# A change to a kernel

A Trainium2 kernel in raw Bass. Each change is traced through the code before it is run; then its result is given, and at the end why.

## The inputs

From the reference program:

~~~python
kernel_name = 'mk_cond_seq_d4_seqx_r4_77bd22'
~~~

The reference program's inputs, by name, type and shape:

~~~text
x: float32 [32, 256, 288]
cond_1152: float32 [32, 288]
L0_cond_w_mod: float32 [288, 1728]
L0_cond_b_mod: float32 [1728]
L0_cond_w_qkv: float32 [288, 864]
L0_cond_b_qkv: float32 [864]
L0_cond_g_q: float32 [18]
L0_cond_g_k: float32 [18]
L0_cond_w_proj: float32 [288, 288]
L0_cond_b_proj: float32 [288]
L0_cond_w1: float32 [288, 1152]
L0_cond_b1: float32 [1152]
L0_cond_w2: float32 [1152, 288]
L0_cond_b2: float32 [288]
L1_cond_qkv_w: float32 [288, 864]
L1_cond_qkv_b: float32 [864]
L1_cond_out_w: float32 [288, 288]
L1_cond_out_b: float32 [288]
L1_cond_w1: float32 [288, 1152]
L1_cond_b1: float32 [1152]
L1_cond_w2: float32 [1152, 288]
L1_cond_b2: float32 [288]
L1_cond_ada_w: float32 [288, 1728]
L1_cond_ada_b: float32 [1728]
L2_cond_w_qkv: float32 [288, 864]
L2_cond_b_qkv: float32 [864]
L2_cond_w_proj: float32 [288, 288]
L2_cond_b_proj: float32 [288]
L2_cond_qn_g: float32 [18]
L2_cond_qn_b: float32 [18]
L2_cond_kn_g: float32 [18]
L2_cond_kn_b: float32 [18]
L2_cond_w1: float32 [288, 1152]
L2_cond_b1: float32 [1152]
L2_cond_w2: float32 [1152, 288]
L2_cond_b2: float32 [288]
L2_cond_w_ada: float32 [288, 1728]
L2_cond_b_ada: float32 [1728]
L3_cond_P: float32 [288, 64]
L3_cond_W: float32 [2016, 288]
L3_cond_b: float32 [2016]
~~~

## The kernel

This version passes the check below. Parts that the changes do not touch are left out, as marked.

~~~python
from contextlib import ExitStack
import numpy as np
import concourse.bass as bass
from concourse import mybir
F32 = mybir.dt.float32
F32R = mybir.dt.float32r
I32 = mybir.dt.int32
ALU = mybir.AluOpType
ACT = mybir.ActivationFunctionType
AX = mybir.AxisListType
B, T, D = 32, 256, 288
H, HD = 16, 18
F = 4 * D
LAYERS = 3
P = 128
NT = T // P
# ... lines 17 to 31 stand in the diff
    r_e=16, r_T=2, r_x=2, r_z=1, r_zs=1, r_y=1, r_ys=1, r_o=2, r_x3=2,
)
def upto(name, run, k):
    return run * PER_RUN[name] + k
def build(nc, t):
    with ExitStack() as ctx:
        def sb(name, shape, dt=F32, at=ctx):
            return at.enter_context(nc.sbuf_tensor(name, shape, dt))
        def ps(name, shape):
            return ctx.enter_context(nc.psum_tensor(name, shape, F32))
        def sem(name):
            return ctx.enter_context(nc.semaphore(name))
        s = {name: sem(name) for name in PER_RUN}
        def wait(eng, name, run, k):
            value = upto(name, run, k)
            if not (isinstance(value, int) and value <= 0):
                eng.wait_ge(s[name], value)
        S = ps("S", [P, 4, 512])
        ABANK = [ps("A0", [P, 512]), ps("A1", [P, 512])]
        MBANK = [ps("M0", [P, 512]), ps("M1", [P, 512])]
        ident = sb("ident", [P, P])
# ... lines 53 to 60 left out
        wqkv = [sb(f"wqkv_{h}", [KP, KC, 3 * D], F32R) for h in ("hi", "lo")]
        wo = [sb(f"wo_{h}", [KP, KC, D], F32R) for h in ("hi", "lo")]
        w1 = [sb(f"w1_{h}", [KP, KC, F], F32R) for h in ("hi", "lo")]
        w2 = [sb(f"w2_{h}", [P, FM, D], F32R) for h in ("hi", "lo")]
        bqkv = sb("bqkv", [P, 3 * D])
        gam = sb("gam", [P, 2 * HD])
        bet = sb("bet", [P, 2 * HD])
# ... lines 68 to 75 left out
        amod = sb("amod", [KP, 6])
        oraw = sb("oraw", [P, 4, T])
# ... lines 78 to 90 stand in the diff
        on = flat[:, 4 * NT * D:5 * NT * D].rearrange("p (t d) -> p t d", t=NT)
# ... lines 92 to 98 stand in the diff
        veA = sb("veA", [P, NT])
        sm = sb("sm", [P, 64])
        nv = sb("nv", [P, 64])
        na = sb("na", [P, 64])
        ny = sb("ny", [P, 64])
        rden = sb("rden", [P, NT, H])
# ... lines 105 to 134 left out
        set_done = sem("set_done")
# ... lines 136 to 149 left out
        V_RING = 2
# ... lines 151 to 154 left out
        def load_m(sp, layer, cs):
            for c in cs:
                ap, rows, cols, _ = m_chunks(layer)[c]
                if c >= V_RING:
                    sp.wait_ge(v_lo, layer * NCH + c - V_RING + 1)
                to = vst[c % V_RING][0:rows, 0:cols]
                if len(ap.shape) == 3:
                    to = to.rearrange("p (k n) -> p k n", k=ap.shape[1])
# ... lines 163 to 169 left out
        def high_m(act, layer, cs):
            for c in cs:
                _, rows, cols, to = m_chunks(layer)[c]
                act.wait_ge(v_in[c % V_RING], 16 * (layer * NCH // V_RING + c // V_RING + 1))
                act.activation(to[0], vst[c % V_RING][0:rows, 0:cols], ACT.Identity).then_inc(v_hi, 1)
        def low_m(pool, layer, cs):
            for c in cs:
                _, rows, cols, to = m_chunks(layer)[c]
# ... lines 178 to 185 left out
        def center(dve, columns, rows):
            by_head = columns.rearrange("p (h d) -> p h d", d=HD)
# ... lines 188 to 204 left out
        for layer in range(LAYERS):
# ... lines 206 to 209 left out
            rot = layer == LAYERS - 1
            eps = QK_EPS[layer]
            early = (0,) if eps is None else (0, 1)
            w = t[layer]
            def qk_run(n):
# ... lines 215 to 221 stand in the diff
                slot(None, None, first)
                slot(first, None, first + 1)
                slot(first + 1, first, first + 2)
                with eng.Fori(start, last - 1) as n:
# ... lines 226 to 235 left out
            with ExitStack() as lc:
                block = lc.enter_context(nc.Block())
                @block.sync
                def _(sp):
# ... lines 240 to 278 left out
                    for to, ap in parameter_loads:
                        sp.dma_start(to, ap).then_inc(p_in, 16)
                    load_m(sp, layer, range(V_RING))
                    slots(sp, slot)
                    sp.wait_ge(s["m_out"], upto("m_out", last, 0))
# ... lines 284 to 295 stand in the diff
                    def M_mod(n):
                        wait(pool, "m_xf", n, 0)
                        pool.tensor_copy(mmod[:, :], modT[:, layer, 6:12, bass.ds(n - first, 1)].rearrange("p c b -> p (c b)")).then_inc(s["m_mod"], 1)
                    def A_rstd(n):
# ... lines 300 to 302 left out
                        pool.tensor_scalar(veA[:, :], mvA[:, :, 1], 1.0, 1e-6, ALU.mult, ALU.add).then_inc(s["a_ve"], 1)
# ... lines 304 to 378 left out
                def _(act):
# ... lines 380 to 382 left out
                    def M_xf(n):
                        wait(act, "m_mod", n, 1)
                        wait(act, "m_hl", n, 0)
                        for c in range(KC):
                            if c != 1:
                                wait(act, "m_xT", n, c // 2 + 1)
                            act.activation(xf2[:, c, :], MBANK[c // 2][0:KP, (c % 2) * T:(c % 2 + 1) * T], ACT.Identity,
                                           bias=mmod[:, c:c + 1], scale=mmod[:, 3 + c:4 + c]).then_inc(s["m_xf"], 1)
                    def M_gelu(n, f):
                        wait(act, "m_h", n, f + 1)
                        if f == 0:
                            wait(act, "m_xl", n, 1)
                        if f >= 2:
                            wait(act, "m_hl", n, f - 1)
                        for i in range(min(2, FM - 2 * f)):
                            op = act.activation(hf[:, f % 2, i * T:(i + 1) * T], MBANK[f % 2][:, i * T:(i + 1) * T],
                                                ACT.Gelu if rot else ACT.Gelu_apprx_tanh, bias=b1T[:, 2 * f + i:2 * f + i + 1])
                        op.then_inc(s["m_hf"], 1)
# ... lines 401 to 442 stand in the diff
                        wait(act, "a_nT", n, 2)
                        act.activation(oh[:, 2, :], ABANK[1][0:KP, 0:T], ACT.Identity).then_inc(s["a_oh"], 1)
                    def R_x(n):
                        b = n - first
                        wait(act, "r_T", b, 1)
                        act.activation(xf2[:, 0:2, :].rearrange("p m c -> p (m c)"), MBANK[1][0:KP, :], ACT.Identity).then_inc(s["r_x"], 1)
                        wait(act, "r_T", b, 2)
                        act.activation(xf2[:, 2, :], MBANK[0][0:KP, 0:T], ACT.Identity).then_inc(s["r_x"], 1)
                    def R_z(n):
                        wait(act, "r_z", n - first, 1)
                        act.activation(zT[:, :], MBANK[1][0:ROT, 0:T], ACT.Identity).then_inc(s["r_zs"], 1)
                    def R_y(n):
                        wait(act, "r_y", n - first, 1)
                        act.activation(yT[:, :], MBANK[0][0:ROT, 0:T], ACT.Identity).then_inc(s["r_ys"], 1)
                    def slot(a, m, p):
                        if a is not None and m is None:
                            high_m(act, layer, range(KC))
                        if a is not None and eps is not None:
# ... lines 461 to 463 left out
                        if m is not None:
                            M_xf(m)
# ... lines 466 to 497 stand in the diff
                        elif rot and m is not None:
                            R_x(m)
                            R_z(m)
                            R_y(m)
                        if a is not None and m is None:
                            high_m(act, layer, (NCH - 1,))
                        if a is not None:
                            load_table(a, 1, ACT.Gelu if rot else ACT.Gelu_apprx_tanh)
                            A_ohi(a)
                    slots(act, slot)
# ... lines 508 to 514 stand in the diff
                    def own(op):
                        op.then_inc(dve_step, 1)
                        state["k"] += 1
                        dve.wait_ge(dve_step, state["from"] + state["k"])
# ... lines 519 to 555 left out
                    def A_xf(n, c):
# ... lines 557 to 561 left out
                        dve.tensor_scalar(xf[:, c, :], MBANK[1][0:KP, (c % 2) * T:(c % 2 + 1) * T], amod[:, 3 + c:4 + c],
                                          amod[:, c:c + 1], ALU.mult, ALU.add).then_inc(s["a_xf"], 1)
                    def A_xl(n):
                        wait(dve, "a_qkv", n, 0)
                        wait(dve, "a_xh", n, 1)
                        dve.tensor_tensor(xl[:, :, :], xf, xh[:, :, :].bitcast(F32), ALU.subtract).then_inc(s["a_xl"], 1)
                    def M_xl(n):
                        wait(dve, "m_h", n, 0)
                        wait(dve, "m_xh", n, 3)
                        dve.tensor_tensor(xl2[:, :, :], xf2, xh2[:, :, :].bitcast(F32), ALU.subtract).then_inc(s["m_xl"], 1)
# ... lines 572 to 583 stand in the diff
                    def A_heads_sum(n):
                        wait(dve, "a_sq", qk_run(n), 1)
                        own(dve.tensor_reduce(nv[:, :], sq.rearrange("p (g d) -> p g d", d=HD), AX.X, ALU.add))
                    def A_heads_rstd(n):
                        own(dve.tensor_scalar(nv[:, :], nv[:, :], 1.0 / HD, eps, ALU.mult, ALU.add))
                        own(dve.tensor_scalar(ny[:, :].bitcast(I32), nv[:, :].bitcast(I32), 1, None, ALU.logical_shift_right))
                        own(dve.tensor_scalar(ny[:, :].bitcast(I32), ny[:, :].bitcast(I32), -1.0, float(NEWTON_MAGIC), ALU.mult, ALU.add))
                        for _ in range(3):
                            own(dve.scalar_tensor_tensor(out=na[:, :], in0=ny[:, :], scalar=-0.5, in1=ny[:, :], op0=ALU.mult, op1=ALU.mult))
# ... lines 593 to 633 stand in the diff
                        dve.tensor_tensor(hl[:, 2 * f:2 * f + m, :].rearrange("p m c -> p (m c)"), hf[:, f % 2, 0:m * T],
                                          hh[:, 2 * f:2 * f + m, :].rearrange("p m c -> p (m c)").bitcast(F32),
                                          ALU.subtract).then_inc(s["m_hl"], 1)
                    def A_max(n, p):
                        wait(dve, "a_S", n, p + 1)
                        if p == 0:
                            wait(dve, "a_nm", n, 0)
                        r = 2 * (p % 2)
# ... lines 642 to 656 stand in the diff
                        wait(dve, "a_pv", n, 2 * i + 2)
                        dve.tensor_copy(oraw[:, 2 * i:2 * i + 2, :].rearrange("p m c -> p (m c)"), ABANK[i][:, :]).then_inc(s["a_o"], 1)
                    def A_out(n):
                        for i in range(NT):
                            wait(dve, "a_oT", n, i + 1)
                            op = dve.reciprocal(rden[:, i, :], ABANK[i][:, :].rearrange("p (h d) -> p h d", h=H)[:, :, 0])
                        own(op)
                        for i in range(NT):
                            v = ABANK[i][:, :].rearrange("p (h d) -> p h d", h=H)
                            dve.tensor_tensor(on[:, i, :].rearrange("p (h d) -> p h d", h=H), v[:, :, 1:1 + HD],
                                              rden[:, i, :].unsqueeze(2).broadcast_to([P, H, HD]), ALU.mult).then_inc(s["a_on"], 1)
# ... lines 668 to 672 left out
                        dve.tensor_tensor(ol[:, 2, :], ABANK[1][0:KP, 0:T], oh[:, 2, :].bitcast(F32), ALU.subtract).then_inc(s["a_ol"], 1)
# ... lines 674 to 699 left out
                    def slot(a, m, p):
# ... lines 701 to 706 left out
                        state["from"] = base + opened * STEPS_P + run_a * STEPS_A + run_m * STEPS_M
# ... lines 708 to 710 left out
                        if m is not None:
# ... lines 712 to 718 stand in the diff
                                dve.wait_ge(v_lo, NCH * (layer + 1))
                            M_norm(m)
                        if a is not None:
                            A_qkv(a, (3, 4))
                            if eps is not None:
                                A_heads_sum(a)
# ... lines 725 to 732 stand in the diff
                            wait(dve, "a_pr", last, 0)
                            low_a(dve, layer + 1)
                        if m is not None:
# ... lines 736 to 764 stand in the diff
                            low_a(dve, layer)
                        if m is not None and rot:
# ... lines 767 to 796 left out
                def _(pe):
# ... lines 798 to 810 left out
                    def A_turn(n, m, part):
                        if part == 0:
                            wait(pe, "a_xn", n, 2)
                            if m is not None:
                                wait(pe, "m_x2", m, 1)
                        else:
                            wait(pe, "a_xf", n, 2)
                        for c in ((0, 1), (2,))[part]:
                            for i in range(NT):
                                op = pe.transpose(MBANK[1][0:KP, (c % 2) * T + i * P:(c % 2) * T + (i + 1) * P],
                                                  xn[:, i, c * KP:(c + 1) * KP], ident[:, :])
                        op.then_inc(s["a_xT"], 1)
                    def A_qkv(n, fills):
                        if fills[0] == 0:
                            wait(pe, "a_xl", n, 1)
                        for f in fills:
                            i, part = (f // 2, f % 2) if f < 4 else (f - 4, 2)
                            if f == 0:
                                wait(pe, "a_ex", n, -1)
                            elif f == 2:
                                wait(pe, "a_ex", n, 0)
                            elif f >= 4:
                                wait(pe, "a_qkvd", n, f - 3)
# ... lines 834 to 908 stand in the diff
                            if i == 0:
                                wait(pe, "a_o", n, 2)
                            for j in range(4):
                                op = pe.transpose(ABANK[i][:, j * P:(j + 1) * P], oraw[:, j, i * P:(i + 1) * P], ident[:, :])
                            op.then_inc(s["a_oT"], 1)
                    def A_turn_n(n):
                        wait(pe, "a_on", n, 2)
                        turn3(on, ABANK, "a_nT", n)
                    def A_proj(n):
                        wait(pe, "a_ol", n, 2)
# ... lines 919 to 974 left out
                    def R_turn(n, p=None):
                        wait(pe, "m_x2", n, 2)
                        if p is not None:
                            wait(pe, "a_xf", p, 3)
                        turn3(xo, MBANK[::-1], "r_T", n)
                    def R_z(n):
                        wait(pe, "r_x", n - first, 2)
                        for k in range(KC):
                            op = pe.matmul(MBANK[1][0:ROT, 0:T], U[:, k, :], xf2[:, k, :], start=(k == 0), stop=(k == KC - 1))
                        op.then_inc(s["r_z"], 1)
                    def R_y(n):
                        wait(pe, "r_zs", n - first, 1)
                        wait(pe, "r_e", n - first, 16)
                        constant_wait(pe)
                        pe.matmul(MBANK[0][0:ROT, 0:T], eb[:, :], zT[:, :], start=True, stop=True).then_inc(s["r_y"], 1)
# ... lines 990 to 993 left out
                    def slot(a, m, p):
                        def down(i, lo, hi):
                            if m is not None and hi > lo:
                                M_down(m, i, lo, hi)
# ... lines 998 to 1024 left out
                        if eps is not None:
                            here = 18 if rot else 12
                            down(0, 0, here)
                            fills = [lambda f=f: down(0, here + (27 - here) * f // 5, here + (27 - here) * (f + 1) // 5) for f in range(5)]
                            if rot:
                                down(1, 0, 9)
                        elif m is not None:
                            fills = [lambda f=f: M_up(m, f) for f in range(2, 5)] + [lambda: down(0, 0, 12), lambda: down(0, 12, 27)]
# ... lines 1033 to 1092 stand in the diff
    HB = B // 2
    with ExitStack() as ctx:
        def sb(name, shape, dt=F32):
            return ctx.enter_context(nc.sbuf_tensor(name, shape, dt))
# ... lines 1097 to 1102 left out
        WJ = 16
# ... lines 1104 to 1115 left out
        after = sb("after", [P, ROT])
# ... lines 1117 to 1183 left out
        def _(pool):
            made = [0]
            def own(op):
                op.then_inc(const, 1)
                made[0] += 1
                pool.wait_ge(const, made[0])
            def keep(tile, rows, op, value, step=1, tilestep=-1):
                view = tile[rows[0]:rows[1], :]
                own(pool.affine_select(out=view, in_=view, compare_op=op, fill=value, base=0,
                                       pattern=[[tilestep, view.shape[1]]], channel_multiplier=step))
# ... lines 1194 to 1245 left out
        def _(dve):
# ... lines 1247 to 1249 left out
            def basis_step(j):
                count = [0]
                def own(op):
                    op.then_inc(g_step, 1)
                    count[0] += 1
                    dve.wait_ge(g_step, j * GS + count[0])
# ... lines 1256 to 1293 left out
            for c in range(NJ):
# ... lines 1295 to 1297 left out
                for h in range(2):
                    to = Bm[h * ROT:(h + 1) * ROT, :, c * WJ:(c + 1) * WJ]
                    at = A4[c % 4][h * ROT:(h + 1) * ROT, :].rearrange("p (j b) -> p b j", b=B)[:, h * HB:(h + 1) * HB, :]
# ... lines 1301 to 1303 left out
                part = Bm[:, :, c * WJ:(c + 1) * WJ]
# ... lines 1305 to 1345 left out
        def _(pe):
# ... lines 1347 to 1380 left out
            def products(left_e, left_f, columns):
                work = [(x, part, lhs, b) for x, part, lhs in ((Em, 0, left_e), (Fm, 2, left_f)) for b in range(HB)]
                for at, (x, part, lhs, b) in enumerate(work):
# ... lines 1384 to 1386 left out
                    for h in range(2):
                        rows = slice(h * ROT, (h + 1) * ROT)
                        bank = part + b * ROT // 512
                        to = b * ROT % 512
# ... lines 1391 to 1411 left out
def kernel(**inputs):
# ... lines 1413 to 1425 left out
    for i, names in enumerate(_LAYER):
        p = f"L{i}_cond_"
        t[i] = {}
        for k, name in names.items():
# ... lines 1430 to 1432 left out
            elif k == "bmod":
                parts = a.reshape(6, KC, KP)
# ... lines 1435 to 1442 left out
    at = np.zeros((ROT, ROT), np.int64)
    at[iu, ju] = at[ju, iu] = np.arange(iu.size)
# ... lines 1445 to 1451 left out
~~~

## The check

Each version is built for the chip and then run in the instruction-level simulator with its race detector on. The run must end, and the outputs must be finite and agree with the reference within bounds. A version can fail by a data race, a semaphore race, a deadlock, NaN or inf, wrong values, a read of memory that it has not written, or a refusal by the build. The simulator fills memory that was never written with NaN and refuses most reads of bytes that still belong to an earlier tile. The race detector takes semaphore waits and drains, with what follows from them, as order. Queue order serves between TensorE's matmuls and transposes, except in the row-tile case below; on another engine it does not order a compute instruction's write after an earlier compute instruction's read, whatever the distance. It also counts as data races, when nothing orders them, two engines on one PSUM bank and 32-partition quadrant, reads included; two matmuls from different row tiles of one tiling mode into one bank and quadrant; and two Pool instructions in which different Q7 cores both read or both write the same 16 partitions, the cores being counted from each operand's start partition. A wait on an engine's compute instruction covers its earlier compute instructions. Most reads of SBUF or PSUM bytes last written under another tensor's name are refused, padding included.

## Change 1, to the kernel above

~~~diff
--- before.py
+++ after.py
@@ -17,15 +17,16 @@
 KC, KP = 3, 96
 FM = F // P
 PAIRS = H // 2
-SLOT = 64
+SLOT = 32
+QUADS = H // 4
 ROT = 64
 SQUARINGS, TAYLOR = 9, 6
 NEWTON_MAGIC = 0x5F3759DF
 QK_EPS = (1e-6, None, 1e-5)
 PER_RUN = dict(
     a_x=16, a_g=16, a_st=1, a_ve=1, a_rs=1, a_xn=2, a_xT=2, a_xf=3, a_xh=1, a_xl=1, a_qkv=6, a_qkvd=6,
-    a_sq=1, a_nrm=1, a_qs=1, a_qh=1, a_kh=2, a_kl=1, a_T=8, a_qT=4, a_kT=4, a_S=16, a_mx=8,
-    a_nm=1, a_T2=4, a_q2a=2, a_q2d=2, a_ex=8, a_pv=4, a_o=2, a_oT=2, a_on=2, a_nT=2, a_oh=2, a_ol=2,
+    a_sq=1, a_nrm=1, a_T=4, a_qhi=2, a_khi=2, a_qlo=2, a_klo=2, a_S=12, a_mx=8,
+    a_nm=1, a_nmT=1, a_nmc=1, a_ex=8, a_pv=4, a_o=2, a_oT=2, a_on=2, a_nT=2, a_oh=2, a_ol=2,
     a_pr=2, a_prd=2, a_gb=1, a_xa=1, a_x1=2, a_warm=2,
     m_g=16, m_bn=2, m_st=1, m_ve=1, m_rs=1, m_xn=2, m_gb=1, m_xb=1, m_xT=2, m_xf=3, m_xh=3, m_xl=1, m_h=5,
     m_hf=5, m_hh=5, m_hl=5, m_y=2, m_x2=2, m_out=16, m_mod=1, a_mod=1,
@@ -78,13 +79,17 @@
         xf = oraw[0:KP, 0:3, :]
         xh = sb("xh", [KP, KC, T], F32R)
         xl = sb("xl", [KP, KC, T], F32R)
-        qs = sb("qs", [P, NT, H, SLOT], F32R)
-        ks = sb("ks", [P, NT, H, SLOT], F32R)
+        qs = sb("qs", [P, NT, H, SLOT])
+        ks = sb("ks", [P, NT, H, SLOT])
         V = sb("V", [P, NT, H, 32])
-        qT = sb("qT", [P, PAIRS, T], F32R)
-        oh, ol = (qT[0:KP, KC * i:KC * i + KC, :] for i in range(2))
-        kT = sb("kT", [P, PAIRS, T], F32R)
-        pT = sb("pT", [P, 4, 2, 512])
+        qT = sb("qT", [P, 2, QUADS, T], F32R)
+        kT = sb("kT", [P, 2, QUADS, T], F32R)
+        oh, ol = (qT[0:KP, i, 0:KC, :] for i in range(2))
+        nm4 = sb("nm4", [P, NT, 4, SLOT])
+        nmT = sb("nmT", [P, T], F32R)
+        pickf = sb("pickf", [P, QUADS, P])
+        pick = sb("pick", [P, QUADS, P], F32R)
+        pT = sb("pT", [P, 2, 4, 512])
         flat = pT[:, :, :, :].rearrange("p s a c -> p (s a c)")
         qk = flat[:, 0:NT * 2 * D].rearrange("p (t c) -> p t c", t=NT)
         sq = flat[:, NT * 2 * D:2 * NT * 2 * D]
@@ -92,7 +97,6 @@
         arrive = ([flat[0:KP, 3 * D * k:3 * D * (k + 1)] for k in range(KC)]
                   + [flat[0:KP, 9 * D:10 * D], xa[0:KP, 0, :], xa[0:KP, 1, :]])
         mx = sb("mx", [P, PAIRS, 2, NT])
-        nmx = sb("nmx", [P, PAIRS, 2, NT])
         stA = sb("stA", [P, NT, 6])
         mvA = sb("mvA", [P, NT, 2])
         rsA = sb("rsA", [P, NT])
@@ -215,7 +219,7 @@
                 return n - B if layer == 2 else n
             def wait_normed(eng, n):
                 if eps is None:
-                    wait(eng, "a_qkvd", n, 6)
+                    wait(eng, "a_qkvd", n, 4)
                 else:
                     wait(eng, "a_nrm", qk_run(n), 1)
             def slots(eng, slot):
@@ -284,12 +288,19 @@
                 @block.gpsimd
                 def _(pool):
                     def constants():
-                        pool.memset(qs[:, :, :, :].bitcast(F32), 0.0).then_inc(set_done, 1)
-                        pool.memset(ks[:, :, :, :].bitcast(F32), 0.0).then_inc(set_done, 1)
+                        pool.memset(qs[:, :, :, :], 0.0).then_inc(set_done, 1)
+                        pool.memset(ks[:, :, :, :], 0.0).then_inc(set_done, 1)
                         pool.memset(V[:, :, :, :], 0.0).then_inc(set_done, 1)
-                        pool.wait_ge(set_done, 3)
-                        pool.memset(ks[:, :, :, 0:2].bitcast(F32), 1.0).then_inc(set_done, 1)
+                        pool.memset(nm4[:, :, :, :], 0.0).then_inc(set_done, 1)
+                        pool.memset(pickf[:, :, :], 0.0).then_inc(set_done, 1)
+                        pool.wait_ge(set_done, 5)
                         pool.memset(V[:, :, :, 0:1], 1.0).then_inc(set_done, 1)
+                        for r in range(4):
+                            pool.wait_ge(set_done, 6 + r)
+                            pool.affine_select(out=pickf[:, :, :], in_=pickf[:, :, :], compare_op=ALU.not_equal, fill=1.0, base=-(SLOT + 1) * r,
+                                               pattern=[[-4, QUADS], [0, P]], channel_multiplier=1).then_inc(set_done, 1)
+                        pool.wait_ge(set_done, 10)
+                        pool.tensor_scalar(pick[:, :, :], pickf[:, :, :], 1.0, 0.0, ALU.mult, ALU.add).then_inc(set_done, 1)
                     def A_mod(n, layer, first):
                         wait(pool, "a_xf", n, 0)
                         pool.tensor_copy(amod[:, :], modT[:, layer, 0:6, bass.ds(n - first, 1)].rearrange("p c b -> p (c b)")).then_inc(s["a_mod"], 1)
@@ -401,42 +412,25 @@
                     def A_square(n):
                         wait(act, "a_qkvd", n, 4)
                         act.activation(sq, qk.rearrange("p t c -> p (t c)"), ACT.Square).then_inc(s["a_sq"], 1)
-                    def A_hi(n):
-                        wait(act, "a_T", n, 0)
-                        wait_normed(act, n)
-                        for i in range(NT):
-                            kv = qk[:, i, D:2 * D].rearrange("p (h d) -> p h d", h=H)
-                            op = act.activation(ks[:, i, :, 2:2 + HD], kv, ACT.Identity)
-                        op.then_inc(s["a_kh"], 1)
-                        wait(act, "a_T2", n, 0)
-                        for i in range(NT):
-                            qv = qk[:, i, 0:D].rearrange("p (h d) -> p h d", h=H)
-                            op = act.activation(qs[:, i, :, 2 + HD:2 + 2 * HD], qv, ACT.Identity)
-                        op.then_inc(s["a_qh"], 1)
-                        for i in range(NT):
-                            kv = qk[:, i, D:2 * D].rearrange("p (h d) -> p h d", h=H)
-                            op = act.activation(ks[:, i, :, 2 + 2 * HD:2 + 3 * HD], kv, ACT.Identity)
-                        op.then_inc(s["a_kh"], 1)
-                    def A_turned(n, f):
+                    def A_hi(n, f):
                         if f == 0:
                             wait(act, "a_S", n, 0)
                             wait(act, "a_pr", n, 0)
                         wait(act, "a_T", n, 2 * f + 1)
-                        act.activation(qT[:, 2 * f:2 * f + 2, :].rearrange("p m c -> p (m c)"), ABANK[0][:, :], ACT.Identity).then_inc(s["a_qT"], 1)
+                        act.activation(qT[:, 0, 2 * f:2 * f + 2, :].rearrange("p m c -> p (m c)"), ABANK[0][:, :], ACT.Identity).then_inc(s["a_qhi"], 1)
                         wait(act, "a_T", n, 2 * f + 2)
-                        act.activation(kT[:, 2 * f:2 * f + 2, :].rearrange("p m c -> p (m c)"), ABANK[1][:, :], ACT.Identity).then_inc(s["a_kT"], 1)
-                    def A_turned2(n, f):
-                        wait(act, "a_T2", n, f + 1)
-                        act.activation(qT[:, 2 * f:2 * f + 2, :].rearrange("p m c -> p (m c)"), ABANK[f % 2][:, :], ACT.Identity).then_inc(s["a_q2a"], 1)
+                        act.activation(kT[:, 0, 2 * f:2 * f + 2, :].rearrange("p m c -> p (m c)"), ABANK[1][:, :], ACT.Identity).then_inc(s["a_khi"], 1)
+                    def A_shift(n):
+                        wait(act, "a_nmT", n, 1)
+                        act.activation(nmT[:, :], ABANK[0][:, 0:T], ACT.Identity).then_inc(s["a_nmc"], 1)
                     def load_table(n, i, function):
                         wait(act, "a_warm", n, i)
                         act.activation(warm[:, i:i + 1], mhalf[:, 0:1], function).then_inc(s["a_warm"], 1)
-                    def A_exp(n, p):
-                        if p >= 4:
-                            wait(act, "a_pv", n, p // 2 - 1)
-                        wait(act, "a_S", n, PAIRS + p + 1)
-                        r = 2 * (p % 2)
-                        act.activation(pT[:, p % 4, :, :], S[:, r:r + 2, :], ACT.Exp, scale=float(HD) ** -0.5).then_inc(s["a_ex"], 1)
+                    def A_exp(n, g, h):
+                        if g >= 2:
+                            wait(act, "a_pv", n, g - 1)
+                        wait(act, "a_S", n, PAIRS + g + 1)
+                        act.activation(pT[:, g % 2, 2 * h:2 * h + 2, :], S[:, 2 * h:2 * h + 2, :], ACT.Exp, scale=float(HD) ** -0.5).then_inc(s["a_ex"], 1)
                     def A_ohi(n):
                         wait(act, "a_nT", n, 1)
                         act.activation(oh[:, 0:2, :].rearrange("p m c -> p (m c)"), ABANK[0][0:KP, :], ACT.Identity).then_inc(s["a_oh"], 1)
@@ -466,32 +460,26 @@
                         if a is None and m is not None and layer < LAYERS - 1:
                             wait(act, "a_pr", last, 0)
                             high_a(act, layer + 1)
-                        if a is not None and eps is None:
-                            A_hi(a)
                         late = a is not None and eps is None
                         if m is not None:
-                            for f in range(2 if late else 5 if rot else 4):
+                            for f in range(2 if late else 5):
                                 M_gelu(m, f)
-                        if a is not None and eps is not None:
-                            A_hi(a)
-                        if m is not None and not late and not rot:
-                            M_gelu(m, 4)
                         if a is not None:
-                            for f in range(4):
-                                if m is not None and late and f in (1, 3):
-                                    M_gelu(m, 2 + f // 2)
-                                A_turned(a, f)
+                            A_hi(a, 0)
                             if m is not None and late:
+                                M_gelu(m, 2)
+                            A_hi(a, 1)
+                            if m is not None and late:
+                                M_gelu(m, 3)
                                 M_gelu(m, 4)
                             load_table(a, 0, ACT.Exp)
-                            A_turned2(a, 0)
-                            A_turned2(a, 2)
-                            for i in range(PAIRS):
-                                A_exp(a, i)
+                            A_shift(a)
+                            for i in range(2 * QUADS):
+                                A_exp(a, i // 2, i % 2)
                                 if m is not None and rot:
-                                    if i == 4:
+                                    if i == 3:
                                         R_x(m)
-                                    if i == 6:
+                                    if i == 5:
                                         R_z(m)
                                     if i == 7:
                                         R_y(m)
@@ -508,7 +496,7 @@
                 @block.vector
                 def _(dve):
                     STEPS_P = 1
-                    STEPS_A = 4 + (14 if eps is not None else 0) + (1 if rot else 0)
+                    STEPS_A = 1 + (14 if eps is not None else 0) + (1 if rot else 0)
                     STEPS_M = 2
                     base = steps[0]
                     state = {}
@@ -572,12 +560,16 @@
                     def A_qkv(n, fills):
                         if fills[0] == 0:
                             wait(dve, "a_pv", n, 0)
+                            if eps is None:
+                                wait(dve, "a_T", n, 0)
                         for f in fills:
                             wait(dve, "a_qkv", n, f + 1)
                             i, part = (f // 2, f % 2) if f < 4 else (f - 4, 2)
-                            to = qk[:, i, part * D:(part + 1) * D] if part < 2 else V[:, i, :, 1:1 + HD]
                             a, b = S[:, f % 4, 0:D], bqkv[:, part * D:(part + 1) * D]
-                            if part == 2:
+                            if part < 2 and eps is not None:
+                                to = qk[:, i, part * D:(part + 1) * D]
+                            else:
+                                to = (qs[:, i, :, 0:HD], ks[:, i, :, 0:HD], V[:, i, :, 1:1 + HD])[part]
                                 a, b = (z.rearrange("p (h d) -> p h d", h=H) for z in (a, b))
                             dve.tensor_tensor(to, a, b, ALU.add).then_inc(s["a_qkvd"], 1)
                     heads = qk.rearrange("p t c -> p (t c)").rearrange("p (g d) -> p g d", d=HD)
@@ -593,41 +585,36 @@
                             own(dve.tensor_tensor(na[:, :], na[:, :], nv[:, :], ALU.mult))
                             own(dve.scalar_tensor_tensor(out=ny[:, :], in0=na[:, :], scalar=1.5, in1=ny[:, :], op0=ALU.add, op1=ALU.mult))
                     def A_heads_norm(n, m):
-                        own(dve.tensor_tensor(heads, heads, ny[:, :].unsqueeze(2).broadcast_to([P, 64, HD]), ALU.mult))
+                        wait(dve, "a_T", n, 0)
+                        by_head = qk.rearrange("p t (x h d) -> p t x h d", x=2, d=HD)
+                        scale = ny[:, :].rearrange("p (t x h) -> p t x h", t=NT, x=2)
+                        for x in range(2):
+                            for j in range(NT):
+                                to = ks[:, j, :, 0:HD] if x and not rot else by_head[:, j, x]
+                                op = dve.tensor_tensor(to, by_head[:, j, x], scale[:, j, x].unsqueeze(2).broadcast_to([P, H, HD]), ALU.mult)
+                        own(op)
                         if m is not None:
                             M_hl(m, 1)
-                        for table, op in ((gam, ALU.mult),) + (((bet, ALU.add),) if rot else ()):
-                            parts = 2 if rot else 1
+                        if rot:
                             for j in range(NT):
-                                part = qk[:, j, 0:parts * D].rearrange("p (x h d) -> p x h d", h=H, d=HD)
-                                step = dve.tensor_tensor(part, part, table[:, 0:parts * HD].rearrange("p (x d) -> p x d", d=HD)
-                                                         .unsqueeze(2).broadcast_to([P, parts, H, HD]), op)
-                            if table is (bet if rot else gam):
-                                step.then_inc(s["a_nrm"], 1)
-                                wait(dve, "a_nrm", qk_run(n), 1)
-                            else:
-                                own(step)
-                                if m is not None:
-                                    M_hl(m, 2)
-                    def A_halves(n):
-                        wait(dve, "a_T2", n, 0)
-                        wait(dve, "a_qkvd", n, 6)
-                        dve.memset(qs[:, :, :, 0:2].bitcast(F32), 0.0)
-                        for i in range(NT):
-                            qv = qk[:, i, 0:D].rearrange("p (h d) -> p h d", h=H)
-                            op = dve.tensor_copy(qs[:, i, :, 2:2 + HD], qv)
-                        own(op)
-                        for i in range(NT):
-                            qv = qk[:, i, 0:D].rearrange("p (h d) -> p h d", h=H)
-                            op = dve.tensor_tensor(qs[:, i, :, 2 + 2 * HD:2 + 3 * HD], qv, qs[:, i, :, 2:2 + HD].bitcast(F32), ALU.subtract)
-                        op.then_inc(s["a_qs"], 1)
-                        wait(dve, "a_kh", n, 1)
-                        wait(dve, "a_T", n, 0)
-                        for i in range(NT):
-                            op = dve.tensor_tensor(
-                                ks[:, i, :, 2 + HD:2 + 2 * HD], qk[:, i, D:2 * D].rearrange("p (h d) -> p h d", h=H),
-                                ks[:, i, :, 2:2 + HD].bitcast(F32), ALU.subtract)
-                        op.then_inc(s["a_kl"], 1)
+                                part = qk[:, j, 0:2 * D].rearrange("p (x h d) -> p x h d", h=H, d=HD)
+                                step = dve.tensor_tensor(part, part, gam[:, :].rearrange("p (x d) -> p x d", d=HD)
+                                                         .unsqueeze(2).broadcast_to([P, 2, H, HD]), ALU.mult)
+                            own(step)
+                            if m is not None:
+                                M_hl(m, 2)
+                        for x, slots_of in ((0, qs), (1, ks))[0:2 if rot else 1]:
+                            for j in range(NT):
+                                step = dve.tensor_tensor(slots_of[:, j, :, 0:HD], by_head[:, j, x],
+                                                         (bet if rot else gam)[:, x * HD:(x + 1) * HD].unsqueeze(1).broadcast_to([P, H, HD]),
+                                                         ALU.add if rot else ALU.mult)
+                        step.then_inc(s["a_nrm"], 1)
+                    def A_lo(n, f):
+                        for x, (bank, done, hi) in enumerate(((ABANK[0], "a_qlo", "a_qhi"), (ABANK[1], "a_klo", "a_khi"))):
+                            wait(dve, hi, n, f + 1)
+                            t = (qT, kT)[x]
+                            dve.tensor_tensor(t[:, 1, 2 * f:2 * f + 2, :].rearrange("p m c -> p (m c)"), bank[:, :],
+                                              t[:, 0, 2 * f:2 * f + 2, :].rearrange("p m c -> p (m c)").bitcast(F32), ALU.subtract).then_inc(s[done], 1)
                     def M_hl(n, f):
                         wait(dve, "m_hh", n, f + 1)
                         m = min(2, FM - 2 * f)
@@ -642,15 +629,10 @@
                         dve.tensor_reduce(mx[:, p, :, :], S[:, r:r + 2, :].rearrange("p a (t k) -> p a t k", t=NT),
                                           AX.X, ALU.max).then_inc(s["a_mx"], 1)
                     def A_negmax(n):
-                        wait(dve, "a_T", n, 8)
+                        wait(dve, "a_nmT", n, 0)
                         wait(dve, "a_mx", n, PAIRS)
-                        own(dve.tensor_scalar(nmx[:, :, :, :], mx[:, :, :, :], -1.0, None, ALU.mult))
-                        view = nmx[:, :, :, :].rearrange("p q a t -> p t (q a)")
-                        own(dve.tensor_copy(qs[:, :, :, 0], view))
-                        dve.tensor_tensor(qs[:, :, :, 1], view, qs[:, :, :, 0].bitcast(F32), ALU.subtract).then_inc(s["a_nm"], 1)
-                    def A_turned2(n, f):
-                        wait(dve, "a_T2", n, f + 1)
-                        dve.tensor_copy(qT[:, 2 * f:2 * f + 2, :].rearrange("p m c -> p (m c)"), ABANK[f % 2][:, :]).then_inc(s["a_q2d"], 1)
+                        dve.tensor_scalar(nm4[:, :, :, 0:H], mx[:, :, :, :].rearrange("p q a t -> p t (q a)").unsqueeze(2).broadcast_to([P, NT, 4, H]),
+                                          -1.0, None, ALU.mult).then_inc(s["a_nm"], 1)
                     def A_oraw(n, p, i):
                         if i == 0 and p is not None:
                             wait(dve, "a_xl", p, 1)
@@ -712,7 +694,7 @@
                             M_stats(m)
                         if a is not None:
                             if m is None and layer == 0:
-                                dve.wait_ge(set_done, 5)
+                                dve.wait_ge(set_done, 11)
                             A_qkv(a, (1, 2) if eps is None else (2,))
                         if m is not None:
                             if isinstance(m, int) and m == first:
@@ -725,8 +707,6 @@
                             A_qkv(a, (5,))
                         if m is not None:
                             M_xl(m)
-                        if a is not None and eps is None:
-                            A_halves(a)
                         if a is not None and eps is not None:
                             A_heads_rstd(a)
                         if a is None and m is not None and layer < LAYERS - 1:
@@ -736,29 +716,29 @@
                             M_hl(m, 0)
                         if a is not None and eps is not None:
                             A_heads_norm(a, m)
-                        if a is not None and eps is not None:
-                            A_halves(a)
+                        if a is not None and eps is None:
+                            A_lo(a, 0)
                         if m is not None:
                             for f in range(1 if a is None or eps is None else 3 if rot else 2,
                                            5 if a is None or eps is not None else 2):
                                 M_hl(m, f)
                         if a is not None:
+                            if eps is not None:
+                                A_lo(a, 0)
                             for i in range(PAIRS):
                                 A_max(a, i)
-                                if m is not None and eps is None and i in (0, 2, 4):
+                                if i == 1:
+                                    A_lo(a, 1)
+                                if m is not None and eps is None and i in (1, 3, 5):
                                     M_hl(m, 2 + i // 2)
                             A_negmax(a)
                         if m is not None:
                             M_x2(m, 0)
-                        if a is not None:
-                            A_turned2(a, 1)
                         if p is not None and (a is not None or layer == 0):
                             A_stats(p)
                         if a is None and m is not None and layer < LAYERS - 1:
                             A_stats(last)
                             A_norm(last)
-                        if a is not None:
-                            A_turned2(a, 3)
                         if p is not None and (a is not None or layer == 0):
                             A_norm(p)
                         if a is None and m is None and layer == 0:
@@ -834,75 +814,69 @@
                             three(S[:, f % 4, 0:D], (xh, xl), wqkv, KC,
                                   lambda x, k: x[:, k, i * P:(i + 1) * P],
                                   lambda wt, k: wt[:, k, part * D:(part + 1) * D]).then_inc(s["a_qkv"], 1)
-                    def A_turn_pairs(bank, x, f):
-                        for p in range(2):
+                    def A_turn_quads(bank, x, f):
+                        for q in range(2):
                             for i in range(NT):
-                                op = pe.transpose(bank[:, p * T + i * P:p * T + (i + 1) * P],
-                                                  x[:, i, 4 * f + 2 * p:4 * f + 2 * p + 2, :].rearrange("p h d -> p (h d)").bitcast(F32), ident[:, :])
+                                op = pe.transpose(bank[:, q * T + i * P:q * T + (i + 1) * P],
+                                                  x[:, i, 8 * f + 4 * q:8 * f + 4 * q + 4, :].rearrange("p h d -> p (h d)"), ident[:, :])
                         return op
                     def A_turn_q(n, f):
                         if f == 0:
                             wait(pe, "a_prd", n, 0)
-                            wait(pe, "a_qh", n, 1)
-                            wait(pe, "a_qs", n, 1)
+                            wait_normed(pe, n)
                         else:
-                            wait(pe, "a_qT", n, f)
-                        A_turn_pairs(ABANK[0], qs, f).then_inc(s["a_T"], 1)
+                            wait(pe, "a_qhi", n, f)
+                            wait(pe, "a_qlo", n, f)
+                        A_turn_quads(ABANK[0], qs, f).then_inc(s["a_T"], 1)
                     def A_turn_k(n, f):
-                        if f == 0:
-                            wait(pe, "a_kh", n, 2)
-                            wait(pe, "a_kl", n, 1)
-                        else:
-                            wait(pe, "a_kT", n, f)
-                        A_turn_pairs(ABANK[1], ks, f).then_inc(s["a_T"], 1)
+                        if f:
+                            wait(pe, "a_khi", n, f)
+                            wait(pe, "a_klo", n, f)
+                        A_turn_quads(ABANK[1], ks, f).then_inc(s["a_T"], 1)
                     def A_scores(n, p):
-                        if p % 2 == 0:
-                            wait(pe, "a_qT", n, p // 2 + 1)
-                            wait(pe, "a_kT", n, p // 2 + 1)
+                        if p % 4 == 0:
+                            wait(pe, "a_qhi", n, p // 4 + 1)
+                            wait(pe, "a_khi", n, p // 4 + 1)
                         if p < 2:
                             wait(pe, "a_qkvd", n, 6)
                         else:
                             wait(pe, "a_mx", n, p - 1)
                         for i in range(NT):
                             for a in range(2):
-                                rows = slice(a * SLOT, (a + 1) * SLOT)
-                                op = pe.matmul(S[:, 2 * (p % 2) + a, i * T:(i + 1) * T], qT[rows, p, i * P:(i + 1) * P], kT[rows, p, :],
+                                r = 2 * (p % 2) + a
+                                rows = slice(SLOT * r, SLOT * (r + 1))
+                                op = pe.matmul(S[:, r, i * T:(i + 1) * T], qT[rows, 0, p // 2, i * P:(i + 1) * P], kT[rows, 0, p // 2, :],
                                                start=True, stop=True)
                         op.then_inc(s["a_S"], 1)
-                    def A_turn_q2(n, f):
-                        if f == 0:
-                            wait(pe, "a_qT", n, 4)
-                            wait(pe, "a_nm", n, 1)
-                        if f == 1:
-                            wait(pe, "a_kT", n, 4)
-                        if f == 2:
-                            wait(pe, "a_q2a", n, 1)
-                        if f == 3:
-                            wait(pe, "a_q2d", n, 1)
-                        A_turn_pairs(ABANK[f % 2], qs, f).then_inc(s["a_T2"], 1)
-                    def A_scoresT(n, p):
-                        if p % 2 == 0:
-                            wait(pe, "a_q2a" if p % 4 == 0 else "a_q2d", n, p // 4 + 1)
-                        if p < 2:
-                            wait(pe, "a_mx", n, PAIRS - 1 + p)
+                    def A_turn_max(n):
+                        wait(pe, "a_qlo", n, 2)
+                        wait(pe, "a_nm", n, 1)
+                        for t in range(NT):
+                            op = pe.transpose(ABANK[0][:, t * P:(t + 1) * P], nm4[:, t, :, :].rearrange("p r h -> p (r h)"), ident[:, :])
+                        op.then_inc(s["a_nmT"], 1)
+                    def A_scoresT(n, g):
+                        if g == 0:
+                            wait(pe, "a_nmc", n, 1)
+                            wait(pe, "a_klo", n, 2)
+                            wait(pe, "a_mx", n, PAIRS)
                         else:
-                            wait(pe, "a_ex", n, p - 1)
+                            wait(pe, "a_ex", n, 2 * g)
                         for i in range(NT):
-                            for a in range(2):
-                                rows = slice(a * SLOT, (a + 1) * SLOT)
-                                op = pe.matmul(S[:, 2 * (p % 2) + a, i * T:(i + 1) * T], kT[rows, p, i * P:(i + 1) * P], qT[rows, p, :],
-                                               start=True, stop=True)
+                            at = slice(i * P, (i + 1) * P)
+                            for j in range(4):
+                                for a in range(4):
+                                    rows = slice(SLOT * a, SLOT * (a + 1))
+                                    keys = (kT[rows, 0, g, at], kT[rows, 0, g, at], kT[rows, 1, g, at], pick[rows, g, :])[j]
+                                    queries = (qT[rows, 0, g, :], qT[rows, 1, g, :], qT[rows, 0, g, :], nmT[rows, :])[j]
+                                    op = pe.matmul(S[:, a, i * T:(i + 1) * T], keys, queries, start=(j == 0), stop=(j == 3))
                         op.then_inc(s["a_S"], 1)
-                    def A_pv(n, j):
-                        if j == 0:
-                            wait(pe, "a_q2a", n, 2)
-                            wait(pe, "a_q2d", n, 2)
-                        wait(pe, "a_ex", n, 2 * j + 2)
+                    def A_pv(n, g):
+                        wait(pe, "a_ex", n, 2 * g + 2)
                         for i in range(NT):
-                            for g in range(4):
-                                op = pe.matmul(ABANK[j // 2][32 * g:32 * g + 32, (j % 2) * T:(j % 2 + 1) * T], V[:, i, 4 * j + g, :],
-                                               pT[:, (2 * j + g // 2) % 4, g % 2, i * T:(i + 1) * T], start=(i == 0), stop=(i == NT - 1),
-                                               tile_position=(0, 32 * g))
+                            for a in range(4):
+                                op = pe.matmul(ABANK[g // 2][32 * a:32 * a + 32, (g % 2) * T:(g % 2 + 1) * T], V[:, i, 4 * g + a, :],
+                                               pT[:, g % 2, a, i * T:(i + 1) * T], start=(i == 0), stop=(i == NT - 1),
+                                               tile_position=(0, 32 * a))
                         op.then_inc(s["a_pv"], 1)
                     def A_turn_o(n):
                         for i in range(NT):
@@ -1033,60 +1007,54 @@
                         else:
                             fills = [lambda: None] * 5
                         if m is None and layer == 0:
-                            pe.wait_ge(set_done, 5)
+                            pe.wait_ge(set_done, 11)
                         A_turn_q(a, 0)
                         A_turn_k(a, 0)
-                        if eps is None:
-                            fills[0]()
+                        fills[0]()
+                        A_scores(a, 0)
+                        A_scores(a, 1)
                         A_turn_q(a, 1)
-                        if eps is not None:
-                            fills[0]()
                         A_turn_k(a, 1)
-                        for f in range(4):
+                        fills[1]()
+                        for f in range(1, 4):
                             A_scores(a, 2 * f)
                             A_scores(a, 2 * f + 1)
-                            if f < 2:
-                                A_turn_q(a, f + 2)
-                                A_turn_k(a, f + 2)
                             fills[f + 1]()
-                        places = ((9, 12, 16, 16, 21, 24, 27), (0, 3, 7, 7, 12, 15, 27), (17, 20, 24, 27, 27, 27, 27))[layer]
+                        places = ((4, 7, 12, 16, 19, 21, 24, 27), (3, 6, 11, 15, 18, 20, 24, 27), (13, 16, 21, 25, 27, 27, 27, 27))[layer]
                         down(1, 9 if rot else 0, places[0])
-                        A_turn_q2(a, 0)
-                        A_turn_q2(a, 1)
+                        A_turn_max(a)
                         down(1, places[0], places[1])
-                        A_turn_q2(a, 2)
-                        A_turn_q2(a, 3)
                         A_scoresT(a, 0)
+                        down(1, places[1], places[2])
                         A_scoresT(a, 1)
-                        down(1, places[1], places[2])
-                        for j in range(1, 4):
-                            A_scoresT(a, 2 * j)
-                            A_scoresT(a, 2 * j + 1)
-                            A_pv(a, j - 1)
-                            if j == 1:
-                                down(1, places[2], places[3])
-                                if p is not None:
-                                    A_turn(p, m, 0)
-                            if p is not None and j == 2:
-                                A_turn(p, m, 1)
-                            if m is not None and rot:
-                                if j == 2:
-                                    R_turn(m, p)
-                                if j == 3:
-                                    R_z(m)
-                                    R_y(m)
+                        A_pv(a, 0)
+                        if p is not None:
+                            A_turn(p, m, 0)
+                        down(1, places[2], places[3])
+                        A_scoresT(a, 2)
+                        A_pv(a, 1)
+                        if p is not None:
+                            A_turn(p, m, 1)
+                        if m is not None and rot:
+                            R_turn(m, p)
+                        down(1, places[3], places[4])
+                        A_scoresT(a, 3)
+                        A_pv(a, 2)
+                        if m is not None and rot:
+                            R_z(m)
+                            R_y(m)
+                        down(1, places[4], places[5])
                         A_pv(a, 3)
-                        down(1, places[3], places[4])
                         if rot and m is not None:
                             R_out(m)
                         A_turn_o(a)
                         if p is not None:
                             A_qkv(p, (0,))
-                        down(1, places[4], places[5])
+                        down(1, places[5], places[6])
                         A_turn_n(a)
                         if p is not None and eps is not None:
                             A_qkv(p, (1,))
-                        down(1, places[5], places[6])
+                        down(1, places[6], places[7])
                         A_proj(a)
                     slots(pe, slot)
 def preamble(nc, t, sem, S, ABANK, MBANK, ident, modT, U, UT, mhalf, gates, expm):
~~~

### Trace

1. Hunks in order.
- Constants: SLOT 64 to 32, QUADS=4, new PER_RUN names (a_T=4, a_S=12, a_qhi, a_khi, a_qlo, a_klo, a_nmT, a_nmc).
- Buffers: qs/ks halve and become F32; qT/kT are [P,2,QUADS,T]; nm4, nmT, pickf and pick are new; pT is [P,2,4,512]; nmx goes.
- `wait_normed` now waits a_qkvd 4.
- Pool constants: set_done counts to 11.
- ACT: `A_hi(n, f)`, `A_shift`, `A_exp(n, g, h)`, new slot order.
- DVE: STEPS_A, `A_qkv` targets, `A_heads_norm`, `A_lo`, `A_negmax`, new slot order.
- PE: quad turns, 32-row scores, `A_turn_max`, four-term `A_scoresT`, `A_pv` by quad, a new `places` table of eight entries and a new tail order.

2. Space. qs and ks each fall from 2·16·64·4 = 8192 to 4096 bytes. nm4 and nmT add 1024 each, pickf and pick 2048 each, and nmx (128) is removed. The net is about 2 KiB less, so space is no issue.

3. Pool constants. Five memsets give 5; `wait_ge(set_done, 5)`; the V ones give 6; r=0 waits 6 and r=3 waits 9, ending at 10; pick waits 10 and gives 11. DVE and PE wait 11. The fill sits where p = 33r+4g: r=0,g=0 gives p=0; r=3,g=3 gives p=111 = 96+15. That is row 32r+(4g+r), head 4g+r in row block r, which is what `pick[rows, g, :]` needs against `nm4[..., 0:H]` transposed.

4. Is any padding unwritten? qs, ks, nm4 and pickf are memset whole under their own names, and ACT writes nmT whole in `A_shift`. Columns 18..31 stay zero, because later writes touch 0:HD (qs, ks) or 0:H (nm4, 0:16). All reads have writers.

5. DVE step counts. Heads: sum 1, rstd 3+9, norm 1, so 14; rot adds one `own(step)`; `A_out` has 1. `STEPS_A = 1 + 14 + rot` agrees.

6. qs/ks reuse. `A_qkv` with eps None waits a_T n,0, and `A_heads_norm` does too, so the previous run's transposes are done. With eps None, PE waits a_qkvd 4, which covers fills 0..3, exactly the q and k parts. The removed A_halves waits guarded A_halves' own reads and writes, which are gone. For qk, the next DVE write waits a_pv n,0, which lies behind PE's wait on a_nrm.

7. ABANK sharing. ACT reads ABANK[0] after a_T 1; DVE `A_lo` reads it after a_qhi 1; `A_turn_q(n, 1)` waits a_qhi 1 and a_qlo 1. ABANK[1] has the same chain with a_khi and a_klo. `A_turn_max` waits a_qlo 2. `A_pv(0)` follows `A_scoresT(0)`, which waits a_nmc 1 and a_klo 2. No two engines meet in a bank here.

8. Do row tiles collide? `A_scores` uses rows 32r and bank r; `A_scoresT` uses rows 32a and bank a. Each bank always gets the same 32-row tile. The four accumulating terms have start only at j=0, and the i=0 group ends before i=1 begins, so the bank-wide clear described in the Trainium skill's "PSUM — Partial Sum Buffer" breaks no open group.

9. Exp ring. `A_scoresT(1)` waits a_ex 2, g=2 waits 4, g=3 waits 6. Exp of g=2 waits a_pv 1; PV(0) is issued before that point. PV(3) waits a_ex 8, and exp of g=3 waits a_pv 2. `A_qkv` f=0 waits 8n−1, so the h=0 half (banks 0,1) of g=3 is done; f=2 waits 8n. This ring moves.

10. Layer 1 (eps None) interlock. PE: turns 0, M_up(2), scores 0,1, turns 1, M_up(3), scores 2,3, M_up(4). DVE: A_lo(0), M_hl(1), A_max 0,1, A_lo(1), M_hl(2), A_max 2,3, M_hl(3), A_max 4,5, M_hl(4). ACT: gelu 0,1, A_hi(0), gelu 2, A_hi(1), gelu 3,4. A_lo(1) needs A_hi(1), which needs gelu 2 (M_up(2), already issued) and turns 1 (needing A_lo(0), already done). On the printed lines no cycle forms; the body of M_up is left out.

11. The tail of the PE slot in layer 2 (rot). `places` there is (13, 16, 21, 25, 27, 27, 27, 27). Running it: down(1, 9, 13); turn_max; down(1, 13, 16); scoresT(0); down(1, 16, 21); scoresT(1); pv(0); A_turn part 0; down(1, places[2], places[3]) = 21..25; scoresT(2); pv(1); A_turn part 1; then `R_turn(m, p)`; only afterwards `down(1, places[3], places[4])` = 25..27.

12. What does R_turn wait for? `wait(pe, "m_x2", n, 2)`, with m_x2=2 per run. So both row tiles of the MLP result must be finished by DVE: `M_x2(m, 0)` and the second one. R_turn transposes xo for both tiles. The second tile's x2 depends on M_down(m, 1), whose full range is 27 and which raises m_y (2 per run, one for each tile).

13. Could m_x2 reach 2 without products 25 and 26? The bodies of M_down and M_x2 are left out, but tile 1's sum is only complete at 27, and m_y=2 leaves one increment per tile. In the old order with (17, 20, 24, 27, ...), `down(1, places[2], places[3])` reached 27 at j == 1, before R_turn at j == 2. The new table delays the last two products past R_turn. Layers 0 and 1 never call R_turn, so their tables are free to run late.

14. The cycle: PE's queue stands at R_turn on m_x2 2n+2; DVE's second M_x2 waits on m_y's second increment; that increment hangs on products 25..26, queued behind R_turn on the same engine. No other engine can raise it. TensorE issues in program order; the Trainium skill's "TensorE: Matmul & The Clock Gate" lets only weight loads move ahead, not a matmul past a blocked wait. `slot(first + 1, first, first + 2)` already has both a and m, so it is met in layer 2's third slot.

15. Remaining places. nm4 waits a_nmT n,0, mx waits a_nm n,0, and oh/ol in qT wait behind a_pr through A_hi. All close. Rounding the max to F32R cancels in softmax, since the shift is equal over all keys of a query.

16. Weighing: no race or unwritten read was found in the printed lines. The stop in layer 2 is certain on every schedule, since it is program order on one queue. Layers 0 and 1 should run through, then the kernel should hang at R_turn. The only doubt is the hidden body of M_down and M_x2.

Verdict before the run: it deadlocks (chance of passing: 4 in 100).

### Result

The version deadlocked.

~~~text
DeadlockException: Deadlock detected!
simulate(): machine quiescent with 13 timeline(s) still parked — deadlock:
  Core 0: PE waits for DVE, DVE waits for PE.
  The program has branches, so an instruction said to be still to come may never run.
  Core 0: PE is stuck at I-12634 (Matmult, kernel.py:800): a_xf (Sem107) is 198 and must be >= 200. DVE I-11293 (TensorScalarPtr, kernel.py:550) would add 1, but comes 3 instructions after I-11287, where DVE is stuck; 5 more instructions would add to it.
  Core 0: DVE is stuck at I-11287 (TensorTensor, kernel.py:674): m_y (Sem154) is 129 and must be >= 130. PE I-12645 (Matmult, kernel.py:945) would add 1, but comes 10 instructions after I-12634, where PE is stuck; 6 more instructions would add to it.
  Core 0: ACT is stuck at I-10728 (Activation, kernel.py:442): r_T (Sem160) is 0 and must be >= 1. PE I-12641 (Matmult, kernel.py:787) would a
~~~

## Trying a fix

Steps 13 and 14 found it: products 25 and 26 run too late. The message stops PE one call earlier, in `A_turn(p, m, 1)` (a_xf 198 of 200), while DVE needs m_y 130. Layer 2's `places[3]` must therefore be 27.

~~~diff
--- before.py
+++ after.py
@@ -1021,5 +1021,5 @@
                             A_scores(a, 2 * f + 1)
                             fills[f + 1]()
-                        places = ((4, 7, 12, 16, 19, 21, 24, 27), (3, 6, 11, 15, 18, 20, 24, 27), (13, 16, 21, 25, 27, 27, 27, 27))[layer]
+                        places = ((4, 7, 12, 16, 19, 21, 24, 27), (3, 6, 11, 15, 18, 20, 24, 27), (13, 16, 21, 27, 27, 27, 27, 27))[layer]
                         down(1, 9 if rot else 0, places[0])
                         A_turn_max(a)
~~~

`down(1, places[2], places[3])` now issues products 21 to 26 before `A_scoresT(2)`, so m_y can reach 130 before PE waits on a_xf and m_x2; later slices are empty and no semaphore count changes. On ACT, `R_x`, `R_z` and `R_y` follow exps whose scores PE has issued by then. The remaining risk is a race or wrong values in layer 2's tail that the stop hid. Chance of passing: 84 in 100.

The patched version passed the check.

The run confirms the order: layer 2 now gets past `A_turn` part 1 and its tail ends without a race or wrong value (not run on a chip). The patch cures the fault and gives up the late place of products 25 and 26. "must therefore be 27" is too strong: `places[4]` is already 27, so calling `down(1, places[3], places[4])` before `A_turn(p, m, 1)` would break the same cycle (not run).

## Why change 1 failed

Code order on each queue decides: the Trainium skill's "TensorE: Matmul & The Clock Gate" keeps matmuls in program order, and its "PSUM — Partial Sum Buffer" has VectorE strict FIFO, so a chip would likely hang too (not run). Before the change, layer 2's row ended its fourth entry at 27, and that slice ran at `j == 1`, ahead of `A_turn(p, m, 1)` at `j == 2`. That DVE runs the `A_xf` which PE awaits only after the instruction stuck on m_y stands on left-out lines; the message shows it, with I-11293 coming 3 instructions after I-11287.

The trace in hindsight. The verdict was right. Steps 11 to 14 decided it: the last two products of tile 1 sit behind a PE wait that depends on them. Step 14's "PE's queue stands at R_turn on m_x2" and step 16's "hang at R_turn" are false: PE stands earlier, in `A_turn` part 1. Step 11 listed that call without testing its wait. `R_turn`'s own wait would close the same cycle (not run). Step 8's "Each bank always gets the same 32-row tile" is false: `A_qkv` also writes S, from 96-row operands. Step 1 lists a_T and a_S among the new names; only their counts are new. The m_y dependence on the late products rested on left-out M_down and M_x2 bodies; the message confirms it. Step 13 cleared layers 0 and 1 without DVE's left-out order; the patched version's pass bears that out.

To carry over. When a change moves filler work later in one engine's queue, test every wait it now falls behind, the other run's included, against what the waited-on engine's own queue is blocked on.
